# Hand-synchronised recommender head: sorted bag gather, fused user representation and a split-precision vocabulary projection over five engines

A Trainium2 kernel in raw Bass, reviewed for correctness before it was run.

## The reference

~~~python
import numpy as np
import jax
import jax.numpy as jnp
def _softmax(x, axis=-1):
    return jax.nn.softmax(x, axis=axis)
def _gelu(x):
    return jax.nn.gelu(x, approximate=True)
def _silu(x):
    return jax.nn.silu(x)
def _sigmoid(x):
    return jax.nn.sigmoid(x)
def _layernorm(x, axis=-1, eps=1e-05):
    m = jnp.mean(x, axis=axis, keepdims=True)
    v = jnp.var(x, axis=axis, keepdims=True)
    return (x - m) / jnp.sqrt(v + eps)
def _scatter_add(tgt, idx, src, axis=0):
    return tgt.at[idx].add(src)
def _segment_sum(src, seg, n):
    return jax.ops.segment_sum(src, seg, n)
kernel_name = 'mk_rec_standalone_d1_rec_r8_3043a9'
def setup_inputs(seed: int=0):
    np.random.seed(seed)
    _w = jnp.asarray
    def _rec_inputs():
        import jax
        import jax.numpy as jnp
        _rk = jax.random.key(seed)
        r_user_rep = -0.000928989 + 1.00043 * jax.random.normal(jax.random.fold_in(_rk, 1), (1024, 512), jnp.float32)
        r_indices = jnp.stack([jax.random.randint(jax.random.fold_in(jax.random.fold_in(_rk, 2), 0), (1024,), 55, 99965, jnp.int32), jax.random.randint(jax.random.fold_in(jax.random.fold_in(_rk, 2), 1), (1024,), 48, 12496, jnp.int32), jax.random.randint(jax.random.fold_in(jax.random.fold_in(_rk, 2), 2), (1024,), 45, 99915, jnp.int32), jax.random.randint(jax.random.fold_in(jax.random.fold_in(_rk, 2), 3), (1024,), 60, 99946, jnp.int32), jax.random.randint(jax.random.fold_in(jax.random.fold_in(_rk, 2), 4), (1024,), 7, 99948, jnp.int32), jax.random.randint(jax.random.fold_in(jax.random.fold_in(_rk, 2), 5), (1024,), 33, 99999, jnp.int32), jax.random.randint(jax.random.fold_in(jax.random.fold_in(_rk, 2), 6), (1024,), 75, 99987, jnp.int32), jax.random.randint(jax.random.fold_in(jax.random.fold_in(_rk, 2), 7), (1024,), 20, 99950, jnp.int32), jax.random.randint(jax.random.fold_in(jax.random.fold_in(_rk, 2), 8), (1024,), 14, 99970, jnp.int32), jax.random.randint(jax.random.fold_in(jax.random.fold_in(_rk, 2), 9), (1024,), 36, 99989, jnp.int32), jax.random.randint(jax.random.fold_in(jax.random.fold_in(_rk, 2), 10), (1024,), 4, 99993, jnp.int32), jax.random.randint(jax.random.fold_in(jax.random.fold_in(_rk, 2), 11), (1024,), 56, 99973, jnp.int32), jax.random.randint(jax.random.fold_in(jax.random.fold_in(_rk, 2), 12), (1024,), 15, 99974, jnp.int32), jax.random.randint(jax.random.fold_in(jax.random.fold_in(_rk, 2), 13), (1024,), 97, 99986, jnp.int32), jax.random.randint(jax.random.fold_in(jax.random.fold_in(_rk, 2), 14), (1024,), 23, 99998, jnp.int32), jax.random.randint(jax.random.fold_in(jax.random.fold_in(_rk, 2), 15), (1024,), 57, 99994, jnp.int32), jax.random.randint(jax.random.fold_in(jax.random.fold_in(_rk, 2), 16), (1024,), 6, 12495, jnp.int32), jax.random.randint(jax.random.fold_in(jax.random.fold_in(_rk, 2), 17), (1024,), 1, 12469, jnp.int32), jax.random.randint(jax.random.fold_in(jax.random.fold_in(_rk, 2), 18), (1024,), 24, 99879, jnp.int32), jax.random.randint(jax.random.fold_in(jax.random.fold_in(_rk, 2), 19), (1024,), 200, 99973, jnp.int32), jax.random.randint(jax.random.fold_in(jax.random.fold_in(_rk, 2), 20), (1024,), 89, 12495, jnp.int32), jax.random.randint(jax.random.fold_in(jax.random.fold_in(_rk, 2), 21), (1024,), 68, 99881, jnp.int32), jax.random.randint(jax.random.fold_in(jax.random.fold_in(_rk, 2), 22), (1024,), 2, 99901, jnp.int32), jax.random.randint(jax.random.fold_in(jax.random.fold_in(_rk, 2), 23), (1024,), 74, 12479, jnp.int32), jax.random.randint(jax.random.fold_in(jax.random.fold_in(_rk, 2), 24), (1024,), 53, 99950, jnp.int32), jax.random.randint(jax.random.fold_in(jax.random.fold_in(_rk, 2), 25), (1024,), 69, 99982, jnp.int32), jax.random.randint(jax.random.fold_in(jax.random.fold_in(_rk, 2), 26), (1024,), 175, 99910, jnp.int32), jax.random.randint(jax.random.fold_in(jax.random.fold_in(_rk, 2), 27), (1024,), 135, 99953, jnp.int32), jax.random.randint(jax.random.fold_in(jax.random.fold_in(_rk, 2), 28), (1024,), 19, 99994, jnp.int32), jax.random.randint(jax.random.fold_in(jax.random.fold_in(_rk, 2), 29), (1024,), 122, 99955, jnp.int32), jax.random.randint(jax.random.fold_in(jax.random.fold_in(_rk, 2), 30), (1024,), 8, 99927, jnp.int32), jax.random.randint(jax.random.fold_in(jax.random.fold_in(_rk, 2), 31), (1024,), 13, 99979, jnp.int32), jax.random.randint(jax.random.fold_in(jax.random.fold_in(_rk, 2), 32), (1024,), 120, 99930, jnp.int32), jax.random.randint(jax.random.fold_in(jax.random.fold_in(_rk, 2), 33), (1024,), 5, 99972, jnp.int32), jax.random.randint(jax.random.fold_in(jax.random.fold_in(_rk, 2), 34), (1024,), 81, 99879, jnp.int32), jax.random.randint(jax.random.fold_in(jax.random.fold_in(_rk, 2), 35), (1024,), 2, 99958, jnp.int32), jax.random.randint(jax.random.fold_in(jax.random.fold_in(_rk, 2), 36), (1024,), 2, 99998, jnp.int32), jax.random.randint(jax.random.fold_in(jax.random.fold_in(_rk, 2), 37), (1024,), 57, 99983, jnp.int32), jax.random.randint(jax.random.fold_in(jax.random.fold_in(_rk, 2), 38), (1024,), 63, 99987, jnp.int32), jax.random.randint(jax.random.fold_in(jax.random.fold_in(_rk, 2), 39), (1024,), 35, 99956, jnp.int32), jax.random.randint(jax.random.fold_in(jax.random.fold_in(_rk, 2), 40), (1024,), 1, 12490, jnp.int32), jax.random.randint(jax.random.fold_in(jax.random.fold_in(_rk, 2), 41), (1024,), 27, 99969, jnp.int32), jax.random.randint(jax.random.fold_in(jax.random.fold_in(_rk, 2), 42), (1024,), 0, 12495, jnp.int32), jax.random.randint(jax.random.fold_in(jax.random.fold_in(_rk, 2), 43), (1024,), 25, 99926, jnp.int32), jax.random.randint(jax.random.fold_in(jax.random.fold_in(_rk, 2), 44), (1024,), 28, 99839, jnp.int32), jax.random.randint(jax.random.fold_in(jax.random.fold_in(_rk, 2), 45), (1024,), 5, 99986, jnp.int32), jax.random.randint(jax.random.fold_in(jax.random.fold_in(_rk, 2), 46), (1024,), 20, 99986, jnp.int32), jax.random.randint(jax.random.fold_in(jax.random.fold_in(_rk, 2), 47), (1024,), 4, 99981, jnp.int32), jax.random.randint(jax.random.fold_in(jax.random.fold_in(_rk, 2), 48), (1024,), 55, 99954, jnp.int32), jax.random.randint(jax.random.fold_in(jax.random.fold_in(_rk, 2), 49), (1024,), 21, 99978, jnp.int32)], axis=1)
        return (r_user_rep, r_indices)
    r_user_rep, r_indices = _rec_inputs()
    def _L0_rec_setup():
        import jax, jax.numpy as jnp
        import numpy as np
        key = jax.random.key(seed)
        ks = jax.random.split(key, 6)
        B, K, V, H = (256, 50, 12500, 512)
        return {'user_rep': jax.random.normal(ks[0], (B, H), dtype=jnp.float32), 'indices': jax.random.randint(ks[1], (B, K), 0, V, dtype=jnp.int64), 'item_embeddings': jax.random.normal(ks[2], (V, H), dtype=jnp.float32), 'W_fuse': jax.random.normal(ks[3], (2 * H, H), dtype=jnp.float32) * (1.0 / np.sqrt(2 * H)), 'b_fuse': jnp.zeros((H,), dtype=jnp.float32), 'W_proj': jax.random.normal(ks[4], (H, V), dtype=jnp.float32) * (1.0 / np.sqrt(H)), 'b_proj': jnp.zeros((V,), dtype=jnp.float32)}
    _L0_rec_all = _L0_rec_setup()
    _L0_rec_in = {k: v for k, v in _L0_rec_all.items() if k in ('item_embeddings', 'W_fuse', 'b_fuse', 'W_proj', 'b_proj')}
    del _L0_rec_all
    return {'r_user_rep': r_user_rep, 'r_indices': r_indices, 'L0_rec_item_embeddings': _L0_rec_in['item_embeddings'], 'L0_rec_W_fuse': _L0_rec_in['W_fuse'], 'L0_rec_b_fuse': _L0_rec_in['b_fuse'], 'L0_rec_W_proj': _L0_rec_in['W_proj'], 'L0_rec_b_proj': _L0_rec_in['b_proj']}
def reference(r_user_rep, r_indices, L0_rec_item_embeddings, L0_rec_W_fuse, L0_rec_b_fuse, L0_rec_W_proj, L0_rec_b_proj):
    import jax
    import jax.numpy as jnp
    def _L0_rec_ref(user_rep, indices, item_embeddings, W_fuse, b_fuse, W_proj, b_proj):
        import jax, jax.numpy as jnp
        import numpy as np
        retrieved = jnp.mean(item_embeddings[indices], axis=1)
        fused_input = jnp.concatenate([user_rep, retrieved], axis=1)
        fused_rep = fused_input @ W_fuse + b_fuse
        logits = fused_rep @ W_proj + b_proj
        return logits
    y = _L0_rec_ref(r_user_rep, r_indices, L0_rec_item_embeddings, L0_rec_W_fuse, L0_rec_b_fuse, L0_rec_W_proj, L0_rec_b_proj)
    return y
_drawn_inputs = setup_inputs
def setup_inputs(seed=0):
    import zlib
    import numpy as np
    out = dict(_drawn_inputs(seed))
    spreads = {'L0_rec_b_fuse': (0.0, 0.1), 'L0_rec_b_proj': (0.0, 0.1)}
    factors = {}
    for name, (base, spread) in spreads.items():
        noise = np.random.default_rng([zlib.crc32(name.encode()), seed]).standard_normal(out[name].shape)
        drawn = base * np.exp(spread * noise) if base else spread * noise
        out[name] = jnp.asarray(drawn.astype(out[name].dtype))
    for name, factor in factors.items():
        out[name] = (out[name] * factor).astype(out[name].dtype)
    return out
~~~

## The kernel

A first version; none has passed the check yet.

The kernel averages 50 embedding rows per user, fuses the mean with the user vector, and projects to 12500 logits. Out-of-range indices clamp to the last row, so each bag is sorted, the last row is weighted by its count, and only 24 candidate rows per user are gathered through an eight-slot ring; a flag guards a slow path for any excess. The projection splits both operands into float32r high and low parts and sums three products in PSUM. Users are processed in groups of three and five blocks, so the gather for the later five blocks runs under the first projection pass.

~~~python
import concourse.bass as bass
from concourse import mybir
from contextlib import ExitStack
P = 128
USERS, BAG, H, V = 1024, 50, 512, 12500
BLOCKS = USERS // P
KT = H // P
CHUNK = 500
CHUNKS = V // CHUNK
SLOTS = 5
ROUNDS = CHUNKS // SLOTS
GROUP = (3, 5)
BANKS = 5
FAST = 24
RING = 8
LAST = V - 1
ACCS = 2
SUM_STEPS = 2 + FAST + 1
AHEAD = 2
REPLACED = -1.0e9
def program(nc, user_t, indices, items, w_fuse, b_fuse, w_proj, b_proj, out):
    f32, f32r, i32 = mybir.dt.float32, mybir.dt.float32r, mybir.dt.int32
    ALU, ACT, AX = mybir.AluOpType, mybir.ActivationFunctionType, mybir.AxisListType
    w_view = w_proj.rearrange("(t p) n -> p t n", p=P)
    ctx = ExitStack()
    with ctx:
        def sb(name, shape, dt=f32):
            return ctx.enter_context(nc.sbuf_tensor(name, shape, dt))
        def sem(name):
            return ctx.enter_context(nc.semaphore(name))
        chunk_bytes, fused_bytes = KT * CHUNK * 4, KT * USERS * 4
        arena = sb("arena", [P, (SLOTS * chunk_bytes + fused_bytes) // 4])
        at = nc.lookup_mloc(arena).addr
        w_raw = nc.alloc_sbuf_tensor_at("w_raw", [P, SLOTS, KT, CHUNK], f32, offset=at)
        w_lo = nc.alloc_sbuf_tensor_at("w_lo", [P, SLOTS, KT, CHUNK], f32r, offset=at)
        user_part = nc.alloc_sbuf_tensor_at("user_part", [P, KT, USERS], f32, offset=at + SLOTS * chunk_bytes)
        fused_lo = nc.alloc_sbuf_tensor_at("fused_lo", [P, KT, USERS], f32r, offset=at + SLOTS * chunk_bytes)
        w_hi = sb("w_hi", [P, SLOTS, KT, CHUNK], f32r)
        fused_hi = sb("fused_hi", [P, KT, USERS], f32r)
        bias = sb("bias", [P, SLOTS, CHUNK])
        stage = sb("stage", [P, BANKS, CHUNK])
        rows = sb("rows", [P, RING, H])
        spill_row = sb("spill_row", [P, H])
        acc = sb("acc", [P, ACCS, H])
        bag = sb("bag", [P, H])
        mean_t = sb("mean_t", [P, H])
        fused = sb("fused", [P, KT, P])
        wf = sb("wf", [P, 2 * KT, H])
        bf = sb("bf", [P, KT])
        ut = sb("ut", [P, KT, USERS])
        last_row = sb("last_row", [P, H])
        raw_index = sb("raw_index", [P, BLOCKS, BAG], i32)
        wrap = sb("wrap", [P, BLOCKS, BAG])
        key = sb("key", [P, BLOCKS, BAG])
        top = sb("top", [P, BLOCKS, FAST])
        index = sb("index", [P, BLOCKS, FAST], i32)
        mask = sb("mask", [P, BLOCKS, FAST])
        rest_index = sb("rest_index", [P, BLOCKS, BAG], i32)
        rest_mask = sb("rest_mask", [P, BLOCKS, BAG])
        n_last = sb("n_last", [P, BLOCKS])
        now_index = sb("now_index", [P, 2, FAST], i32)
        now_mask = sb("now_mask", [P, FAST])
        spill_index = sb("spill_index", [P, 1], i32)
        spill_mask = sb("spill_mask", [P, 1])
        rest_max = sb("rest_max", [P, 1])
        rest_any = sb("rest_any", [P, 1])
        ones = sb("ones", [P, 1])
        spills = sb("spills", [1, 1], i32)
        ident = sb("ident", [P, P])
        bank = [ctx.enter_context(nc.psum_tensor(f"bank{n}", [P, 512], f32)) for n in range(8)]
        ps_mean, ps_fused, ps_flag = bank[BANKS], bank[BANKS + 1], bank[BANKS + 2]
        index_in, last_in, weights_in = sem("index_in"), sem("last_in"), sem("weights_in")
        w_in = [sem(f"w_in{s}") for s in range(SLOTS)]
        w_hi_done, w_lo_done = sem("w_hi_done"), sem("w_lo_done")
        row_in = [sem(f"row_in{r}") for r in range(RING)]
        vec_step = sem("vec_step")
        zeroed, ident_done, ones_done = sem("zeroed"), sem("ident_done"), sem("ones_done")
        index_now = sem("index_now")
        rest_flagged, flag_summed, flag_ready = sem("rest_flagged"), sem("flag_summed"), sem("flag_ready")
        spill_named, spill_in, spill_added = sem("spill_named"), sem("spill_in"), sem("spill_added")
        user_done, user_kept = sem("user_done"), sem("user_kept")
        bag_turned, mean_ready = sem("bag_turned"), sem("mean_ready")
        fuse_done, fused_ready, fused_hi_done, fused_lo_done = (
            sem("fuse_done"), sem("fused_ready"), sem("fused_hi_done"), sem("fused_lo_done"))
        unit_done = sem("unit_done")
        evacuated = [sem(f"evacuated{k}") for k in range(BANKS)]
        stored = [sem(f"stored{k}") for k in range(BANKS)]
        def flat(t):
            return t[:, :, :].rearrange("p b k -> p (b k)")
        def units(j, g):
            first = sum(GROUP[:g])
            for m in range(GROUP[g]):
                u = j * GROUP[g] + m
                yield first + m, u
        def uses(i, u, g):
            return (SLOTS * GROUP[0] * ROUNDS // BANKS if g else 0) + i * (SLOTS * GROUP[g] // BANKS) + u // BANKS
        def unit_number(i, u, g):
            return (SLOTS * GROUP[0] * ROUNDS if g else 0) + i * (SLOTS * GROUP[g]) + u
        block = ctx.enter_context(nc.Block())
        @block.sync
        def _(sp):
            sp.dma_start(raw_index[:, :, :], indices.rearrange("(b p) k -> p b k", p=P)).then_inc(index_in, 16)
            sp.dma_start(last_row[:, :], items[LAST:V, :].to_broadcast([P, H])).then_inc(last_in, 16)
            sp.dma_start(wf[:, :, :], w_fuse.rearrange("(t p) n -> p t n", p=P)).then_inc(weights_in, 16)
            sp.dma_start(ut[:, :, :], user_t.rearrange("(t p) n -> p t n", p=P)).then_inc(weights_in, 16)
            with nc.allow_non_contiguous_dma(reason="512 biases, once"):
                sp.dma_start(bf[:, :], b_fuse.rearrange("(t p) -> p t", p=P)).then_inc(weights_in, 16)
            def load(slot, chunk_start):
                sp.dma_start(w_raw[:, slot, :, :], w_view[:, :, bass.ds(chunk_start, CHUNK)]).then_inc(w_in[slot], 16)
                sp.dma_start(bias[:, slot, :],
                             b_proj[:, bass.ds(chunk_start, CHUNK)].to_broadcast([P, CHUNK])).then_inc(w_in[slot], 16)
            def store(i, j, g):
                for b, u in units(j, g):
                    k = u % BANKS
                    sp.wait_ge(evacuated[k], uses(i, u, g) + 1)
                    sp.dma_start(out[b * P:(b + 1) * P, bass.ds(i * (SLOTS * CHUNK) + j * CHUNK, CHUNK)],
                                 stage[:, k, :]).then_inc(stored[k], 16)
            def body(i, g, then):
                for j in range(SLOTS):
                    slot = (j + SLOTS - 1) % SLOTS
                    if j == 0:
                        load(slot, i * (SLOTS * CHUNK) + slot * CHUNK)
                    elif then is not None:
                        load(slot, then * (SLOTS * CHUNK) + slot * CHUNK)
                    store(i, j, g)
            for slot in range(SLOTS - 1):
                load(slot, slot * CHUNK)
            with sp.Fori(0, ROUNDS - 1) as i:
                body(i, 0, i + 1)
            body(ROUNDS - 1, 0, 0)
            with sp.Fori(0, ROUNDS - 1) as i:
                body(i, 1, i + 1)
            body(ROUNDS - 1, 1, None)
            for k in range(BANKS):
                sp.wait_ge(stored[k], 16 * (BLOCKS * CHUNKS // BANKS))
        @block.gpsimd
        def _(pool):
            pool.memset(ident[:, :], 0.0).then_inc(zeroed, 1)
            pool.memset(ones[:, :], 1.0).then_inc(ones_done, 1)
            pool.wait_ge(zeroed, 1)
            pool.affine_select(out=ident[:, :], in_=ident[:, :], compare_op=ALU.not_equal, fill=1.0,
                               base=0, pattern=[[-1, P]], channel_multiplier=1).then_inc(ident_done, 1)
            def fetch(into, entry, done):
                pool.indirect_dma_start(into, None, items, bass.IndirectOffsetOnAxis(entry, 0),
                                        bounds_check=LAST - 1, oob_is_err=False).then_inc(done, 16)
            def fetch_block(b, half):
                pool.tensor_copy(now_index[:, half, :], flat(index)[:, bass.ds(b * FAST, FAST)]).then_inc(index_now, 1)
                pool.wait_ge(index_now, b + 1)
                for j in range(FAST):
                    if j < RING:
                        pool.wait_ge(vec_step, SORT_STEPS + b * SUM_STEPS - RING + j)
                    else:
                        pool.wait_ge(vec_step, SORT_STEPS + b * SUM_STEPS + 2 + j - RING + 1)
                    fetch(rows[:, j % RING, :], now_index[:, half, j:j + 1], row_in[j % RING])
                pool.wait_ge(flag_ready, 1)
                spill = pool.value_load(spills[0:1, 0:1], min_val=0, max_val=1)
                with pool.If(spill):
                    with pool.Fori(0, BAG) as c:
                        pool.wait_ge(spill_named, b * BAG + c + 1)
                        fetch(spill_row[:, :], spill_index[:, 0:1], spill_in)
            with pool.Fori(0, BLOCKS // 2) as i:
                fetch_block(2 * i, 0)
                fetch_block(2 * i + 1, 1)
        @block.scalar
        def _(act):
            def split_hi(slot, use):
                act.wait_ge(w_in[slot], 32 * (use + 1))
                nc.scalar.activation(w_hi[:, slot, :, :], w_raw[:, slot, :, :], ACT.Copy).then_inc(w_hi_done, 1)
            def fuse(b):
                act.wait_ge(bag_turned, b + 1)
                nc.scalar.activation(mean_t[:, :], ps_mean[:, :], ACT.Copy, scale=1.0 / BAG).then_inc(mean_ready, 1)
                act.wait_ge(fused_ready, b + 1)
                nc.scalar.activation(fused_hi[:, :, bass.ds(b * P, P)], fused[:, :, :], ACT.Copy).then_inc(fused_hi_done, 1)
            act.wait_ge(weights_in, 48)
            for t in range(KT):
                for half in range(2):
                    n = 2 * t + half
                    act.wait_ge(user_done, n + 1)
                    nc.scalar.activation(user_part[:, t, half * 512:half * 512 + 512], bank[n][:, :], ACT.Identity,
                                         bias=bf[:, t:t + 1]).then_inc(user_kept, 1)
            for slot in range(AHEAD):
                split_hi(slot, 0)
            with act.Fori(0, GROUP[0]) as b:
                fuse(b)
            def body(i, g, ahead=SLOTS):
                for j in range(ahead):
                    slot = (j + AHEAD) % SLOTS
                    split_hi(slot, i + g * ROUNDS + (j + AHEAD) // SLOTS)
                if g == 0:
                    fuse(i + GROUP[0])
            with act.Fori(0, ROUNDS) as i:
                body(i, 0)
            with act.Fori(0, ROUNDS - 1) as i:
                body(i, 1)
            body(ROUNDS - 1, 1, SLOTS - AHEAD)
        @block.tensor
        def _(pe):
            pe.wait_ge(weights_in, 48)
            for t in range(KT):
                for half in range(2):
                    n = 2 * t + half
                    for k in range(KT):
                        mm = nc.tensor.matmul(bank[n][:, :], wf[:, k, t * P:(t + 1) * P],
                                              ut[:, k, half * 512:half * 512 + 512], start=k == 0, stop=k == KT - 1)
                    mm.then_inc(user_done, 1)
            pe.wait_ge(user_kept, 2 * KT)
            pe.wait_ge(rest_flagged, 1)
            pe.wait_ge(ones_done, 1)
            nc.tensor.matmul(ps_flag[0:1, 0:1], rest_any[:, :], ones[:, :], start=True, stop=True).then_inc(flag_summed, 1)
            pe.wait_ge(ident_done, 1)
            def turn_bag(b):
                pe.wait_ge(vec_step, SORT_STEPS + (b + 1) * SUM_STEPS)
                pe.wait_ge(mean_ready, b)
                for t in range(KT):
                    mm = nc.tensor.transpose(ps_mean[:, t * P:(t + 1) * P], bag[:, t * P:(t + 1) * P], ident[:, :])
                mm.then_inc(bag_turned, 1)
            def fuse(b):
                pe.wait_ge(mean_ready, b + 1)
                pe.wait_ge(fused_ready, b)
                for t in range(KT):
                    for k in range(KT):
                        mm = nc.tensor.matmul(ps_fused[:, t * P:(t + 1) * P], wf[:, KT + k, t * P:(t + 1) * P],
                                              mean_t[:, k * P:(k + 1) * P], start=k == 0, stop=k == KT - 1)
                mm.then_inc(fuse_done, 1)
            with pe.Fori(0, GROUP[0]) as b:
                turn_bag(b)
                fuse(b)
            def unit(i, j, b, u, g):
                k = u % BANKS
                pe.wait_ge(evacuated[k], uses(i, u, g))
                for t in range(KT):
                    hi, lo = fused_hi[:, t, b * P:(b + 1) * P], fused_lo[:, t, b * P:(b + 1) * P]
                    nc.tensor.matmul(bank[k][:, 0:CHUNK], hi, w_hi[:, j, t, :], start=t == 0, stop=False)
                    nc.tensor.matmul(bank[k][:, 0:CHUNK], hi, w_lo[:, j, t, :], start=False, stop=False)
                    mm = nc.tensor.matmul(bank[k][:, 0:CHUNK], lo, w_hi[:, j, t, :], start=False, stop=t == KT - 1)
                return mm
            def body(i, g):
                for j in range(SLOTS):
                    pe.wait_ge(w_lo_done, (i + g * ROUNDS) * SLOTS + j + 1)
                    last_chunk = g == 0 and j == SLOTS - 1
                    if last_chunk:
                        turn_bag(i + GROUP[0])
                    for b, u in units(j, g):
                        unit(i, j, b, u, g).then_inc(unit_done, 1)
                        if last_chunk and b == 0:
                            fuse(i + GROUP[0])
            pe.wait_ge(fused_lo_done, GROUP[0])
            with pe.Fori(0, ROUNDS) as i:
                body(i, 0)
            pe.wait_ge(fused_lo_done, BLOCKS)
            with pe.Fori(0, ROUNDS) as i:
                body(i, 1)
        @block.vector
        def _(dve):
            steps = [0]
            def step(instruction):
                steps[0] += 1
                instruction.then_inc(vec_step, 1)
                return steps[0]
            v = nc.vector
            step(v.memset(rows[:, :, :], 0.0))
            step(v.memset(spill_row[:, :], 0.0))
            dve.wait_ge(index_in, 16)
            n = step(v.tensor_scalar(wrap[:, :, :], raw_index[:, :, :], 0.0, float(V), ALU.is_lt, ALU.mult))
            dve.wait_ge(vec_step, n)
            n = step(v.tensor_tensor(key[:, :, :], raw_index[:, :, :], wrap[:, :, :], ALU.add))
            dve.wait_ge(vec_step, n)
            n = step(v.tensor_scalar(key[:, :, :], key[:, :, :], 0.0, float(LAST), ALU.max, ALU.min))
            dve.wait_ge(vec_step, n)
            n = step(v.tensor_scalar(key[:, :, :], key[:, :, :], -1.0, None, ALU.mult))
            dve.wait_ge(vec_step, n)
            n = step(v.tensor_scalar(wrap[:, :, :], key[:, :, :], -float(LAST), None, ALU.is_equal))
            dve.wait_ge(vec_step, n)
            step(v.tensor_reduce(n_last[:, :], wrap[:, :, :], AX.X, ALU.add))
            for e in range(0, FAST, 8):
                for b in range(BLOCKS):
                    n = step(v.max(top[:, b, e:e + 8], key[:, b, :]))
                dve.wait_ge(vec_step, n)
                for b in range(BLOCKS):
                    n = step(v.match_replace(key[:, b, :], top[:, b, e:e + 8], key[:, b, :], REPLACED))
                dve.wait_ge(vec_step, n)
            step(v.tensor_scalar(index[:, :, :], top[:, :, :], -1.0, None, ALU.mult))
            step(v.tensor_scalar(mask[:, :, :], top[:, :, :], -float(LAST), None, ALU.is_gt))
            step(v.tensor_scalar(rest_index[:, :, :], key[:, :, :], -1.0, None, ALU.mult))
            n = step(v.tensor_scalar(rest_mask[:, :, :], key[:, :, :], -float(LAST), None, ALU.is_gt))
            dve.wait_ge(vec_step, n)
            assert steps[0] == SORT_STEPS
            v.tensor_reduce(rest_any[:, :], rest_mask[:, :, :], AX.XY, ALU.max).then_inc(rest_flagged, 1)
            dve.wait_ge(flag_summed, 1)
            v.tensor_scalar(spills[0:1, 0:1], ps_flag[0:1, 0:1], 1.0, None, ALU.min).then_inc(flag_ready, 1)
            dve.wait_ge(flag_ready, 1)
            spill = dve.value_load(spills[0:1, 0:1], min_val=0, max_val=1)
            def sum_start(b):
                done = SORT_STEPS + b * SUM_STEPS
                dve.wait_ge(vec_step, done)
                v.tensor_copy(now_mask[:, :], flat(mask)[:, bass.ds(b * FAST, FAST)]).then_inc(vec_step, 1)
                v.tensor_scalar(acc[:, 0, :], last_row[:, :], n_last[:, bass.ds(b, 1)], None, ALU.mult).then_inc(vec_step, 1)
            def add_row(b, j):
                done = SORT_STEPS + b * SUM_STEPS + 2
                dve.wait_ge(vec_step, done + max(0, j - 1))
                dve.wait_ge(row_in[j % RING], 16 * (b * (FAST // RING) + j // RING + 1))
                part, row, m = acc[:, j % ACCS, :], rows[:, j % RING, :], now_mask[:, j:j + 1]
                if j == 1:
                    v.tensor_scalar(part, row, m, None, ALU.mult).then_inc(vec_step, 1)
                else:
                    v.scalar_tensor_tensor(part, row, m, part, ALU.mult, ALU.add).then_inc(vec_step, 1)
            def sum_end(b):
                done = SORT_STEPS + b * SUM_STEPS + 2 + FAST
                dve.wait_ge(vec_step, done)
                with dve.If(spill):
                    with dve.Fori(0, BAG) as c:
                        dve.wait_ge(spill_added, 3 * (b * BAG + c))
                        v.tensor_copy(spill_mask[:, :], flat(rest_mask)[:, bass.ds(b * BAG + c, 1)]).then_inc(spill_added, 1)
                        v.tensor_copy(spill_index[:, :], flat(rest_index)[:, bass.ds(b * BAG + c, 1)]).then_inc(spill_named, 1)
                        dve.wait_ge(spill_in, 16 * (b * BAG + c + 1))
                        dve.wait_ge(spill_added, 3 * (b * BAG + c) + 1)
                        v.scalar_tensor_tensor(acc[:, 0, :], spill_row[:, :], spill_mask[:, :], acc[:, 0, :],
                                               ALU.mult, ALU.add).then_inc(spill_added, 2)
                    dve.wait_ge(spill_added, 3 * (b + 1) * BAG)
                dve.wait_ge(bag_turned, b)
                v.tensor_tensor(bag[:, :], acc[:, 0, :], acc[:, 1, :], ALU.add).then_inc(vec_step, 1)
            def fuse_add(b):
                dve.wait_ge(fuse_done, b + 1)
                dve.wait_ge(fused_hi_done, b)
                dve.wait_ge(fused_lo_done, b)
                v.tensor_tensor(fused[:, :, :], ps_fused[:, :].rearrange("p (t u) -> p t u", t=KT),
                                user_part[:, :, bass.ds(b * P, P)], ALU.add).then_inc(fused_ready, 1)
            def fuse_lo(b):
                dve.wait_ge(fused_hi_done, b + 1)
                dve.wait_ge(fused_ready, b + 1)
                v.tensor_tensor(fused_lo[:, :, bass.ds(b * P, P)], fused[:, :, :],
                                fused_hi[:, :, bass.ds(b * P, P)].bitcast(f32), ALU.subtract).then_inc(fused_lo_done, 1)
            def split_lo(i, slot):
                dve.wait_ge(w_hi_done, i * SLOTS + slot + 1)
                v.tensor_tensor(w_lo[:, slot, :, :], w_raw[:, slot, :, :],
                                w_hi[:, slot, :, :].bitcast(f32), ALU.subtract).then_inc(w_lo_done, 1)
            def evacuate(i, j, u, g):
                k = u % BANKS
                dve.wait_ge(unit_done, unit_number(i, u, g) + 1)
                dve.wait_ge(stored[k], 16 * uses(i, u, g))
                v.tensor_tensor(stage[:, k, :], bank[k][:, 0:CHUNK], bias[:, j, :], ALU.add).then_inc(evacuated[k], 1)
            dve.wait_ge(last_in, 16)
            dve.wait_ge(user_kept, 2 * KT)
            for slot in range(AHEAD):
                split_lo(0, slot)
            with dve.Fori(0, GROUP[0]) as b:
                sum_start(b)
                for j in range(FAST):
                    add_row(b, j)
                sum_end(b)
                fuse_add(b)
                fuse_lo(b)
            def body(i, g, ahead=SLOTS):
                b = i + GROUP[0]
                for j in range(SLOTS):
                    if j < ahead:
                        split_lo(i + g * ROUNDS + (j + AHEAD) // SLOTS, (j + AHEAD) % SLOTS)
                    if g == 0 and j < SLOTS - 1:
                        per = FAST // (SLOTS - 1)
                        if j == 0:
                            sum_start(b)
                        for r in range(j * per, (j + 1) * per):
                            add_row(b, r)
                        if j == SLOTS - 2:
                            sum_end(b)
                    for m, (_, u) in enumerate(units(j, g)):
                        evacuate(i, j, u, g)
                        if g == 0 and j == SLOTS - 1 and m == 1:
                            fuse_add(b)
                    if g == 0 and j == SLOTS - 1:
                        fuse_lo(b)
            with dve.Fori(0, ROUNDS) as i:
                body(i, 0)
            with dve.Fori(0, ROUNDS - 1) as i:
                body(i, 1)
            body(ROUNDS - 1, 1, SLOTS - AHEAD)
SORT_STEPS = 2 + 6 + FAST // 8 * 2 * BLOCKS + 4
def kernel(r_user_rep, r_indices, L0_rec_item_embeddings, L0_rec_W_fuse, L0_rec_b_fuse, L0_rec_W_proj, L0_rec_b_proj):
    import numpy as np
    import concourse.bacc as bacc
    from concourse.bass_utils import run_bass_kernel_spmd
    nc = bacc.Bacc("TRN2", target_bir_lowering=False, num_devices=1)
    given = {
        "user_t": np.ascontiguousarray(np.asarray(r_user_rep).T),
        "indices": np.ascontiguousarray(r_indices),
        "items": np.ascontiguousarray(L0_rec_item_embeddings),
        "w_fuse": np.ascontiguousarray(L0_rec_W_fuse),
        "b_fuse": np.ascontiguousarray(L0_rec_b_fuse),
        "w_proj": np.ascontiguousarray(L0_rec_W_proj),
        "b_proj": np.ascontiguousarray(L0_rec_b_proj).reshape(1, V),
    }
    args = [nc.dram_tensor(name, a.shape, mybir.dt.from_np(a.dtype), kind="ExternalInput").ap()
            for name, a in given.items()]
    out = nc.dram_tensor("out", (USERS, V), mybir.dt.float32, kind="ExternalOutput").ap()
    program(nc, *args, out)
    got = run_bass_kernel_spmd(nc, [given], core_ids=[0])
    return got.results[0]["out"]
~~~

## The check

The check is the build for the chip, then a run in the instruction-level simulator with its race detector on. The run must end, and the outputs must be finite and agree with the reference within bounds. The ways it can end:

A. it passes
B. a data race: two accesses to the same memory (SBUF, PSUM or DRAM) that nothing orders, a PSUM bank conflict among them
C. a semaphore race: a wait that different increments can meet, or an increment or clear that is not ordered with a wait and can change what the wait sees
D. deadlock or hang: instructions wait on each other for ever, whether the build finds the cycle, the simulator stops, or the run times out
E. NaN or inf turns up in an output or on the way
F. wrong values: finite, but they differ from the reference by more than the check allows
G. a read of memory that was never written or still holds another tile's data, or an access out of bounds
H. the build refuses the kernel: no space, an operand or instruction that the hardware rules do not allow, or a check of the builder such as low-precision accumulation
I. the chip stops the program with an error

## The review, before the run

**Least trusted place: the first copy of `index` on GpSimd.** VectorE writes `index` once, at step 57. Steps 1–8 are the preparation, 9–56 the three sort passes, and 57–60 `index`, `mask`, `rest_index` and `rest_mask`, so `SORT_STEPS` is 60.

GpSimd reads it in `pool.tensor_copy(now_index[:, half, :], flat(index)[:, bass.ds(b * FAST, FAST)])`, the first instruction of `fetch_block`. Before it the queue holds two memsets, `pool.wait_ge(zeroed, 1)` and the `affine_select`. None of these waits on VectorE. The following `pool.wait_ge(index_now, b + 1)` counts the copy itself.

The first `vec_step` wait comes after the copy. For `b = 0`, `j = 0` it asks for 60 + 0 − 8 + 0 = 52, which is still before step 57. That formula protects ring slots and says nothing about `index`.

The block-0 copy therefore runs while VectorE is still at its memsets or waiting for the index DMA. It takes unwritten bytes, and VectorE later writes the same bytes without having observed the read. From `b = 1` the copy is ordered, because block 0's `j = 8` fetch waits for 63.

The stale words are int32, so no NaN need surface. A large garbage index is dropped by `oob_is_err=False`, and the slot keeps its zeros. The unordered read and write of `index` should be reported before any comparison.

**Ring and sums.** A block takes 2 + 24 + 1 = 27 steps. Slot j was last used by row 16 + j of block b − 1, which is step 60 + 27b − 8 + j, exactly the wait. `row_in` expects 16·(3b + j//8 + 1), with one DMA in flight per slot. `add_row` waits `done + max(0, j - 1)`, which covers the accumulator two rows back. Skipped rows read memset zeros or an earlier row left in the slot, and `mask` is 0 for them. The `now_index` halves alternate, and a half is rewritten only after its gathers were consumed.

**Weights.** SP reloads a slot only after `store` for its previous chunk waited on every `evacuated[k]`, so the PE reads and bias reads are over. `w_in` receives 32 per use. `w_hi_done` and `w_lo_done` both number use·5 + slot + 1. `w_lo` overwrites `w_raw` elementwise after ScalarE has read it. Safe.

**Output.** Group 0 uses each bank 3 times per round and group 1 uses it 5 times; 15 + 25 = 40 matches the final `stored` wait of 640. `unit_done` runs to 75 + 125 = 200. `stage[k]` waits for its store. Safe.

**PSUM.** All eight user banks are drained by `user_kept` 8 before reuse. Banks 5 and 6 are guarded by `mean_ready` and `fused_ready`. The four column groups in `ps_fused` run one after another. The Trainium skill's page "PSUM — Partial Sum Buffer" says a new start clears only written-bits, not data, so earlier groups survive.

**Fusion.** `fused`, `mean_t` and `bag` each have return waits. `fused_lo` replaces a `user_part` block only after `fused_ready`. PE waits for `fused_lo_done` 3, then 8.

**Deadlock.** ScalarE's look-ahead of two slots needs chunks 0 and 1 evacuated, which VectorE does at j = 0 and j = 1, before its matching `split_lo` at j = 3 and j = 4. PE's `fuse` sits between units 0 and 1, and VectorE calls `fuse_add` after unit 1. No cycle found.

**Space and build.** The tensors sum to about 207.6 kB per partition against about 212,800 usable bytes. The float32r operands are written as float32r. Aliased allocation and the builder calls are a small remaining risk.

**Numerics.** With correct indices, the last-row count plus 24 masked rows covers a mean of about 12 in-range entries per bag. The spill path is very unlikely to run. Three float32r products are accurate enough.

A 1%, B 77%, C 2%, D 2%, E 2%, F 4%, G 7%, H 4%, I 1%

Forecast: B.

## The result

The version read memory that it had not written, or went out of bounds.

~~~text
RuntimeError: Attempt to read data for sbuf tensor index (id: 29) accessed memory that's uninitialized
~~~

## The repair

A later version passed the same check. Against the failing version:

~~~diff
--- before.py
+++ after.py
@@ -77,6 +77,8 @@
         zeroed, ident_done, ones_done = sem("zeroed"), sem("ident_done"), sem("ones_done")
         index_now = sem("index_now")
         rest_flagged, flag_summed, flag_ready = sem("rest_flagged"), sem("flag_summed"), sem("flag_ready")
+        asked, store_asked = sem("asked"), sem("store_asked")
+        spill_closed = sem("spill_closed")
         spill_named, spill_in, spill_added = sem("spill_named"), sem("spill_in"), sem("spill_added")
         user_done, user_kept = sem("user_done"), sem("user_kept")
         bag_turned, mean_ready = sem("bag_turned"), sem("mean_ready")
@@ -113,6 +115,7 @@
                 for b, u in units(j, g):
                     k = u % BANKS
                     sp.wait_ge(evacuated[k], uses(i, u, g) + 1)
+                    sp.sem_inc(store_asked, 1)
                     sp.dma_start(out[b * P:(b + 1) * P, bass.ds(i * (SLOTS * CHUNK) + j * CHUNK, CHUNK)],
                                  stage[:, k, :]).then_inc(stored[k], 16)
             def body(i, g, then):
@@ -140,9 +143,11 @@
             pool.wait_ge(zeroed, 1)
             pool.affine_select(out=ident[:, :], in_=ident[:, :], compare_op=ALU.not_equal, fill=1.0,
                                base=0, pattern=[[-1, P]], channel_multiplier=1).then_inc(ident_done, 1)
+            bound = pool.to_reg(LAST - 1)
             def fetch(into, entry, done):
+                pool.sem_inc(asked, 1)
                 pool.indirect_dma_start(into, None, items, bass.IndirectOffsetOnAxis(entry, 0),
-                                        bounds_check=LAST - 1, oob_is_err=False).then_inc(done, 16)
+                                        bounds_check=bound, oob_is_err=False).then_inc(done, 16)
             def fetch_block(b, half):
                 pool.tensor_copy(now_index[:, half, :], flat(index)[:, bass.ds(b * FAST, FAST)]).then_inc(index_now, 1)
                 pool.wait_ge(index_now, b + 1)
@@ -158,6 +163,7 @@
                     with pool.Fori(0, BAG) as c:
                         pool.wait_ge(spill_named, b * BAG + c + 1)
                         fetch(spill_row[:, :], spill_index[:, 0:1], spill_in)
+            pool.wait_ge(vec_step, SORT_STEPS)
             with pool.Fori(0, BLOCKS // 2) as i:
                 fetch_block(2 * i, 0)
                 fetch_block(2 * i + 1, 1)
@@ -306,9 +312,9 @@
                     v.scalar_tensor_tensor(part, row, m, part, ALU.mult, ALU.add).then_inc(vec_step, 1)
             def sum_end(b):
                 done = SORT_STEPS + b * SUM_STEPS + 2 + FAST
-                dve.wait_ge(vec_step, done)
                 with dve.If(spill):
                     with dve.Fori(0, BAG) as c:
+                        dve.wait_ge(vec_step, done)
                         dve.wait_ge(spill_added, 3 * (b * BAG + c))
                         v.tensor_copy(spill_mask[:, :], flat(rest_mask)[:, bass.ds(b * BAG + c, 1)]).then_inc(spill_added, 1)
                         v.tensor_copy(spill_index[:, :], flat(rest_index)[:, bass.ds(b * BAG + c, 1)]).then_inc(spill_named, 1)
@@ -317,6 +323,8 @@
                         v.scalar_tensor_tensor(acc[:, 0, :], spill_row[:, :], spill_mask[:, :], acc[:, 0, :],
                                                ALU.mult, ALU.add).then_inc(spill_added, 2)
                     dve.wait_ge(spill_added, 3 * (b + 1) * BAG)
+                    dve.sem_inc(spill_closed, 1)
+                dve.wait_ge(vec_step, done)
                 dve.wait_ge(bag_turned, b)
                 v.tensor_tensor(bag[:, :], acc[:, 0, :], acc[:, 1, :], ALU.add).then_inc(vec_step, 1)
             def fuse_add(b):
~~~

## Which parts matter

Each of these was run through the same check:

- only the part of the repair at lines 80 to 80 (from `spill_named, spill_in, spill_added = sem("spill_named"), sem("spill_in`) of the failing version: read memory that it had not written, or went out of bounds, as before
- only the part of the repair at lines 161 to 161 (from `with pool.Fori(0, BLOCKS // 2) as i:`) of the failing version: passed the check
- only the part of the repair at lines 309 to 312 (from `dve.wait_ge(vec_step, done)`) of the failing version: read memory that it had not written, or went out of bounds, as before

## Why

**The fault.** The first GpSimd read of `index` is not ordered after the VectorE write that fills it.

`index` has one writer, `step(v.tensor_scalar(index[:, :, :], top[:, :, :], -1.0, None, ALU.mult))`. By count it is step 57 of `SORT_STEPS` = 60: two memsets, six preparation steps, 48 sort steps (3 passes × 2 × 8 blocks), then four closing steps with `index` first. Nothing else initialises the tensor.

`index` has one reader, `pool.tensor_copy(now_index[:, half, :], flat(index)[:, bass.ds(b * FAST, FAST)])`, the first instruction of `fetch_block`. Ahead of it GpSimd has two memsets, `pool.wait_ge(zeroed, 1)` and the `affine_select`. The only wait there is on GpSimd's own semaphore. VectorE must memset `rows` and `spill_row`, wait for the index DMA and run the whole sort before step 57.

So the copy for block 0 runs first and reads bytes that nobody has written. The message names exactly this tensor: "accessed memory that's uninitialized".

The waits that do mention `vec_step` come after the copy. For b = 0, j = 0 the value is 60 + 0 − 8 + 0 = 52, below 57, and it protects a ring slot rather than `index`. For b = 1 the copy is ordered: block 0's last fetch, j = 23, waits for 60 + 2 + 23 − 8 + 1 = 78. Only block 0's copy can be the offender.

**What cures it.** The repair adds `pool.wait_ge(vec_step, SORT_STEPS)` before `with pool.Fori(0, BLOCKS // 2) as i:`. Run alone, that part passed.

It is a cure and does not merely silence the check. VectorE issues no step past 60 until its own `dve.wait_ge(vec_step, n)` for 60 is met, so the count reaches 60 only when all sixty steps, the `index` write among them, have completed. That one instruction writes all eight blocks of `index`, so one wait before the loop serves every trip. It also removes the opposite hazard, VectorE overwriting `index` while GpSimd still reads it.

**What has nothing to do with it.** Declaring `asked`, `store_asked` and `spill_closed` was run alone and failed as before. Moving `dve.wait_ge(vec_step, done)` from the head of `sum_end` into the spill loop was run alone and failed as before; the same wait added after the spill block was not part of that run.

The increments `sp.sem_inc(store_asked, 1)`, `pool.sem_inc(asked, 1)` and `dve.sem_inc(spill_closed, 1)` have no wait on them in the lines shown. They were not run by themselves. `bound = pool.to_reg(LAST - 1)` and its use were not run by themselves either. Since the one wait passes without any of these, the check does not need them.

**Not settled.** The message gives no instruction and no trip; both follow from the count above. Whether the race detector would have reported the same pair, had the read been allowed to proceed, is not shown. A wait for 57 instead of 60 was not run.

## On a chip

It could do harm on a chip too: the engines run in parallel and are ordered only by semaphores, as the Trainium skill's page "Trainium Architecture — The Big Picture" states, so the copy could take whatever bytes lay in `index`. By the code, where those bytes are not the right indices, block 0's 128 users would gather wrong rows or skip them while the correct `mask` weighted them, giving wrong means. No chip run is shown.

## The review in hindsight

The review named the right line and the right cause, with correct counts: step 57 for the write, 52 for the first wait, and order restored from b = 1. It chose another letter, B at 77% with G at 7%.

The step that went wrong is "The unordered read and write of `index` should be reported before any comparison." It assumed that the pair would surface as a race, and "The stale words are int32, so no NaN need surface" assumed that the read itself would be let through. Yet the review had already written that the copy "takes unwritten bytes".

The code settles which access comes first. `index` is written once and has no earlier memset, unlike `rows`. The reader has only three GpSimd instructions and a wait on one of them ahead of it, while the writer sits behind a DMA and 56 steps. The read therefore comes first and meets memory never written; a refusal at that access precedes any later conflict with the write at step 57.

## What to carry to other kernels

For each consumer on another engine, find the waits before its first read and check that the value of one of them covers the producer's step; a wait placed after the read does not count, and one computed for a buffer's reuse counts only if its value also covers that step. Check trip zero separately, since later trips may be ordered by waits inside earlier ones. When an unordered pair is found, ask which side runs first: if the reader does and the buffer has no earlier write, the first report can be an uninitialised read rather than a race.
